# Two-layer graph network: relational sums, gated messages, GRU, two normalisations

A Trainium2 kernel in raw Bass, and a series of changes to it. Each change is traced through the code, then its result is given.

The kernel handles 6250 nodes as 49 blocks of 128 rows, taken four at a time as 13 quads, and 206250 edges as 124 groups. Layer 0 builds a table of node features times relation weights, gathers its rows per edge by indirect DMA and accumulates windowed sums into `sums_t`; `by_case` picks between a windowed path and a path that visits every window. The tensor engine transposes `sums_t` back to rows, the vector engine adds `x_rows`, and a row normalisation feeds the message and attention products of layer 1. A GRU in column chunks, a feature normalisation and a last row normalisation in `OUT_BATCHES` follow, with vector and scalar sharing the blocks of `node_rows` and sync storing one quad at a time. Each engine runs its own program, ordered by semaphores whose starting values stand for buffers that are free at the outset.

## The inputs

The reference program's inputs, by name, type and shape:

~~~text
x: float32 [6250, 128]
src: int32 [206250]
dst: int32 [206250]
edge_type_8: int32 [206250]
edge_weight: float32 [206250]
L0_gnn_rel_emb: float32 [8, 128, 128]
L1_gnn_W_msg: float32 [128, 128]
L1_gnn_b_msg: float32 [128]
L1_gnn_W_att: float32 [256, 1]
L1_gnn_b_att: float32 [1]
L1_gnn_W_ih: float32 [384, 128]
L1_gnn_b_ih: float32 [384]
L1_gnn_W_hh: float32 [384, 128]
L1_gnn_b_hh: float32 [384]
L1_gnn_gamma: float32 [128]
L1_gnn_beta: float32 [128]
~~~

## The kernel

This version passes the check below. Parts that the changes do not touch are left out, as marked.

~~~python
import concourse.bass as bass
from concourse import mybir
from contextlib import ExitStack
F32 = mybir.dt.float32
I32 = mybir.dt.int32
F16 = mybir.dt.float16
U32 = mybir.dt.uint32
ALU = mybir.AluOpType
ACT = mybir.ActivationFunctionType
AX = mybir.AxisListType
P = 128
NODES = 6250
FEAT = 128
RELS = 8
EDGES = 206250
EPS = 1e-5
TILES = 13
GROUP = TILES * P
GROUPS = -(-EDGES // GROUP)
LAST_EDGES = EDGES - (GROUPS - 1) * GROUP
SLOTS = 4
ROUNDS = GROUPS // SLOTS
WINDOW = 58
WINDOWS = -(-NODES // WINDOW)
BLOCKS = -(-NODES // P)
LAST_ROWS = NODES - (BLOCKS - 1) * P
PADDED = BLOCKS * P
SUM_COLS = PADDED + WINDOW
CHUNK = 448
CHUNKS = PADDED // CHUNK
MSG_ROW = FEAT + 1
MSG_ALL = FEAT + 2
PANEL = 8
PANELS = -(-GROUPS // PANEL)
LAST_PANEL = GROUPS - (PANELS - 1) * PANEL
CHUNK_BLOCKS = 7
COUNT_CHUNKS = BLOCKS // CHUNK_BLOCKS
BANK_BLOCKS = 8
BANKS = -(-BLOCKS // BANK_BLOCKS)
BANK_COLS = BANK_BLOCKS * WINDOW
PANEL_COLS = PANEL * WINDOW
TILE_WINDOW = 16
KEYS = BLOCKS * TILE_WINDOW
TILE_START = [min(max(round(P * NODES / EDGES * t) - 5, 0), WINDOW - TILE_WINDOW) for t in range(TILES)]
HOT_SLOTS = 4
WORDS = 6
ROWS_WORD = 4
COUNT_COLS = BLOCKS * WINDOW
NO_MATCH = -1.0
REL_TURN = 8
REL_TURNS = (BLOCKS - 1) // REL_TURN
BASE_TURN = 1
WORDS_TURN = 2
WORD_STORES = 4
QUAD = 4
QUAD_COLS = QUAD * P
QUADS = -(-BLOCKS // QUAD)
OUT_BATCHES = ((0, 4), (4, 8), (8, 11), (11, QUADS))
assert TILE_START[-1] + TILE_WINDOW == WINDOW and PANELS % 2 == 0 and COUNT_CHUNKS * CHUNK_BLOCKS == BLOCKS
assert GROUPS % WORD_STORES == 0 and REL_TURNS * REL_TURN + 1 == BLOCKS and ROUNDS * SLOTS == GROUPS and (BLOCKS - 1) % 4 == 0 and CHUNKS * CHUNK == PADDED
def build(nc, x, src, dst, edge_type, edge_weight, rel_emb, w_msg, b_msg, w_att, b_att, w_ih, b_ih,
          w_hh, b_hh, gamma, beta, out):
    ctx = ExitStack()
    with ctx:
        def sb(name, shape, dt=F32):
            return ctx.enter_context(nc.sbuf_tensor(name, shape, dt))
        def sem(name):
            return ctx.enter_context(nc.semaphore(name))
        rel_table = nc.dram_tensor("rel_table", (NODES, RELS * FEAT), F32, kind="Internal").ap()
        rel_table_rows = rel_table.rearrange("n (r f) -> (n r) f", r=RELS)
        count_table = nc.dram_tensor("count_table", (GROUPS, P, COUNT_COLS), F16, kind="Internal").ap()
        edge_table = nc.dram_tensor("edge_table", (P, GROUPS * WORDS * TILES), I32, kind="Internal").ap()
        msg_table = nc.dram_tensor("msg_table", (NODES, MSG_ROW), F32, kind="Internal").ap()
        ident = sb("ident", [P, P])
        ones = sb("ones", [P, P])
        window_iota_i = sb("window_iota_i", [P, WINDOW], I32)
        window_iota = sb("window_iota", [P, WINDOW])
        window_start_i = sb("window_start_i", [P, WINDOWS], I32)
        window_start = sb("window_start", [P, WINDOWS])
        eps = sb("eps", [P, 1])
        rel_w = sb("rel_w", [P, RELS, FEAT])
        table_w = sb("table_w", [P, MSG_ALL])
        table_bias = sb("table_bias", [P, MSG_ALL])
        att_dst = sb("att_dst", [P, 1])
# ... lines 85 to 120 left out
        stats = sb("stats", [P, BLOCKS, 6])
        norm = sb("norm", [P, 8, BLOCKS])
        bn_stats = sb("bn_stats", [P, CHUNKS, 6])
        bn = sb("bn", [P, 8])
# ... lines 125 to 149 left out
        psum = ctx.enter_context(nc.psum_tensor("psum", [P, 8, 512], F32))
# ... lines 151 to 183 left out
            def __init__(self, tag, slots):
                self.words_here = [sem(f"words_here_{tag}{s}") for s in range(slots)]
                self.rows_here = [sem(f"rows_here_{tag}{s}") for s in range(slots)]
                self.sigmoids_ready = sem(f"sigmoids_ready_{tag}")
                self.shifted = sem(f"shifted_{tag}")
                self.select_ready = sem(f"select_ready_{tag}")
                self.summed = sem(f"summed_{tag}")
                self.added = sem(f"added_{tag}")
# ... lines 192 to 206 left out
        sums_turned = sem("sums_turned")
        rows_added = sem("rows_added")
        row_stats = sem("row_stats")
        norm_step = [sem(f"norm_step{n}") for n in range(1 + len(OUT_BATCHES))]
        std_ready = [sem(f"std_ready{n}") for n in range(1 + len(OUT_BATCHES))]
        x1_rows_ready = sem("x1_rows_ready")
        x1_turned = sem("x1_turned")
        x1_copied = sem("x1_copied")
        msg_mm = sem("msg_mm")
        msg_biased = sem("msg_biased")
        msg_stored = [sem(f"msg_stored{s}") for s in range(4)]
        att_mm = sem("att_mm")
        att_copied = sem("att_copied")
        att_end_clear = sem("att_end_clear")
        gates_mm = sem("gates_mm")
        rz_ready = sem("rz_ready")
        n_input = sem("n_input")
        n_step = sem("n_step")
        n_ready = sem("n_ready")
        h_step = sem("h_step")
        h_ready = sem("h_ready")
        h_stats = sem("h_stats")
        bn_step = sem("bn_step")
        bn_std = sem("bn_std")
        bn_ready = sem("bn_ready")
        y_scaled = sem("y_scaled")
        y_turned = sem("y_turned")
        y_copied = sem("y_copied")
        y_stats = sem("y_stats")
        out_dve = sem("out_dve")
        out_act = sem("out_act")
        out_stored = sem("out_stored")
        block = ctx.enter_context(nc.Block())
        def bank_width(c):
            return min(BANK_BLOCKS, BLOCKS - c * BANK_BLOCKS) * WINDOW
        def over_blocks(engine, body):
            with engine.Fori(0, (BLOCKS - 1) // 4) as r:
                for s in range(4):
                    body(r * 4 + s, r, s)
            body(BLOCKS - 1, (BLOCKS - 1) // 4, 0)
        def quad_blocks(q):
            return range(q * QUAD, min((q + 1) * QUAD, BLOCKS))
        def quad_cols(q):
            return slice(q * QUAD_COLS, min((q + 1) * QUAD_COLS, PADDED))
        def quad_width(q):
            return len(quad_blocks(q)) * P
        def quad_rows(array, q):
            rows = array[q * QUAD_COLS:min((q + 1) * QUAD_COLS, NODES), :]
            blocks = len(quad_blocks(q))
            return rows.rearrange("(b p) f -> p b f", b=blocks), P if blocks > 1 else LAST_ROWS
        def rel_turns(engine, body, first, end):
            with engine.Fori(first, end) as turn:
                for s in range(REL_TURN):
                    body(turn * REL_TURN + s, turn, s)
        def load_edges(engine, to, array, here):
            full = (GROUPS - 1) * GROUP
            engine.dma_start(to[0:GROUPS - 1, :],
                             array[0:full].rearrange("(g e) -> g e", e=GROUP)).then_inc(here, 16)
            engine.dma_start(to[GROUPS - 1:GROUPS, 0:LAST_EDGES],
                             array[full:EDGES].rearrange("(g e) -> g e", g=1)).then_inc(here, 16)
        def msg_block(i):
            return row_space[:, columns(i, MSG_ALL)]
        def columns(i, width):
            return slice(i * width, (i + 1) * width) if isinstance(i, int) else bass.ds(i * width, width)
        def by_case(engine, windows_fit, every):
            case_value = engine.value_load(case_i[0:1, 0:1], min_val=0, max_val=1)
            with engine.If(case_value < 1):
                windows_fit()
            with engine.Else():
                every()
        def over_panels(engine, body):
            with engine.Fori(0, PANELS // 2 - 1) as turn:
                for parity in range(2):
                    body(turn * 2 + parity, turn, parity, PANEL)
            body(PANELS - 2, PANELS // 2 - 1, 0, PANEL)
            body(PANELS - 1, PANELS // 2 - 1, 1, LAST_PANEL)
        WORD_COLS = WORDS * TILES
        def load_words(sp, g, s, here):
            sp.dma_start(words[:, s, :, :].rearrange("p w t -> p (w t)"),
                         edge_table[:, columns(g, WORD_COLS)]).then_inc(here, 16)
        @block.sync
        def _(sp):
            def load_x(turn, half):
                first = turn * REL_TURN + half * 4
                sp.wait_ge(x_turned, first + 4)
                sp.dma_start(x_slots[:, half * 4:half * 4 + 4, :],
                             x[bass.ds(first * P, 4 * P), :].rearrange("(b p) f -> p b f", b=4))\
                  .then_inc(x_here[half], 16)
            def store_rows(i, turn, s):
                sp.wait_ge(rel_copied, i + 3)
                rows = LAST_ROWS if isinstance(i, int) and i == BLOCKS - 1 else P
                sp.dma_start(rel_table[bass.ds(i * P, rows), :], table_slots[0:rows, s % 4, :])\
                  .then_inc(rel_stored[s % 4], 16)
# ... lines 300 to 317 left out
            def words_layer0():
                with sp.Fori(0, ROUNDS) as r:
                    for s in range(SLOTS):
                        g = r * SLOTS + s
                        sp.wait_ge(one_window.added, g + 1)
                        load_words(sp, g, s, one_window.words_here[s])
            def words_all(layer):
                sems = all_windows[layer]
                def run():
                    with sp.Fori(0, GROUPS) as g:
                        sp.wait_ge(sems.added, g * WINDOWS + 1)
                        load_words(sp, g, 0, sems.words_here[0])
                return run
            by_case(sp, words_layer0, words_all(0))
            def counts_layer1():
                for s in range(2):
                    sp.wait_ge(counts_stored[s], 16 * (2 * ROUNDS + 1))
                def load_counts(k, turn, parity, groups):
                    for c in range(COUNT_CHUNKS):
                        sp.wait_ge(factors_ready, k * BLOCKS + (c + 1) * CHUNK_BLOCKS)
                        cols = slice(c * CHUNK_BLOCKS * WINDOW, (c + 1) * CHUNK_BLOCKS * WINDOW)
                        counts_from = count_table[bass.ds(k * PANEL, groups), :, cols]
                        sp.dma_start(counts[:, c, 0:groups, :], counts_from.rearrange("g p n -> p g n"))\
                          .then_inc(counts_here[c], 16)
                over_panels(sp, load_counts)
            def tables_layer1():
                sp.wait_ge(msg_biased, QUADS + 2)
                def store_messages(i, r, s):
                    rows = LAST_ROWS if isinstance(i, int) and i == BLOCKS - 1 else P
                    sp.dma_start(msg_table[bass.ds(i * P, rows), :], msg_block(i)[0:rows, 0:MSG_ROW])\
                      .then_inc(msg_stored[s], 16)
                over_blocks(sp, store_messages)
                words_all(1)()
            by_case(sp, counts_layer1, tables_layer1)
            for q in range(QUADS):
                sp.wait_ge(out_dve, q + 1)
                sp.wait_ge(out_act, min(q + 1, QUADS - 1))
                to, partitions = quad_rows(out, q)
                sp.dma_start(to, node_rows[0:partitions, quad_cols(q)].rearrange("p (b f) -> p b f", f=FEAT))\
                  .then_inc(out_stored, 16)
            sp.wait_ge(out_stored, 16 * QUADS)
        @block.gpsimd
        def _(pool):
            pool.memset(ident[:, :], 0.0).then_inc(ident_made, 1)
            pool.memset(ones[:, :], 1.0).then_inc(consts_made, 1)
            pool.memset(eps[:, :], EPS).then_inc(consts_made, 1)
            pool.wait_ge(ident_made, 1)
            pool.affine_select(out=ident[:, :], in_=ident[:, :], compare_op=ALU.not_equal, fill=1.0,
                               base=0, pattern=[[-1, P]], channel_multiplier=1).then_inc(ident_made, 1)
            for t in range(TILES):
                last = pool.memset(tile_starts[:, t:t + 1], float(TILE_START[t]))
            last.then_inc(starts_made, 1)
            pool.memset(base_row[:, :], 0).then_inc(base_clear, 1)
            pool.wait_ge(pads_set, 5)
            load_edges(pool, raw_src.bitcast(I32), src, raw_here)
            load_edges(pool, raw_type.bitcast(I32), edge_type, raw_here)
            load_edges(pool, raw_weight, edge_weight, raw_here)
            pool.dma_start(table_w[:, 0:FEAT], w_msg).then_inc(weights_here, 16)
            pool.dma_start(table_w[:, FEAT:MSG_ROW], w_att[0:FEAT, :]).then_inc(weights_here, 16)
            pool.dma_start(table_w[:, MSG_ROW:MSG_ALL], w_att[FEAT:2 * FEAT, :]).then_inc(weights_here, 16)
            pool.dma_start(att_dst[:, :], w_att[FEAT:2 * FEAT, :]).then_inc(weights_here, 16)
            pool.dma_start(table_bias[:, 0:FEAT],
                          b_msg.rearrange("(a f) -> a f", a=1).broadcast_to((P, b_msg.shape[0]))).then_inc(weights_here, 16)
# ... lines 381 to 403 left out
            pool.memset(sums_t[:, :], 0.0).then_inc(sums_clear, 1)
            def gather_group(table, width, plane, s, rows_here):
                pool.sem_inc(gathers_begun, 1)
                for t in range(TILES):
                    pool.indirect_dma_start(
                        out=gathered[:, s, t, 0:width], out_offset=None, in_=table,
                        in_offset=bass.IndirectOffsetOnAxis(ap=words[:, s, plane, t:t + 1].bitcast(U32),
                                                            axis=0)).then_inc(rows_here, 16)
            def gather_layer0():
                sems = one_window
                with pool.Fori(0, ROUNDS) as r:
                    for s in range(SLOTS):
                        pool.wait_ge(sems.words_here[s], (r + 1) * 16)
                        gather_group(rel_table_rows, FEAT, ROWS_WORD, s, sems.rows_here[s])
            def gather_all(layer, table, width):
                sems = all_windows[layer]
                def run():
                    with pool.Fori(0, GROUPS) as g:
                        pool.wait_ge(sems.words_here[0], (g + 1) * 16)
                        gather_group(table, width, ROWS_WORD + layer, 0, sems.rows_here[0])
                return run
            for s in range(4):
                pool.wait_ge(rel_stored[s], 16 * ((BLOCKS - 1) // 4 + (2 if s == 0 else 1)))
            pool.wait_ge(base_ready, 1)
            pool.wait_ge(consts_cast, 3)
            by_case(pool, gather_layer0, gather_all(0, rel_table_rows, FEAT))
            pool.wait_ge(rows_added, QUADS + 4)
            pool.memset(sums_t[:, :], 0.0).then_inc(sums_clear, 1)
            def q_windows():
                def fill(k, turn, parity, groups):
                    pool.wait_ge(sigmoids_ready, (k + 1) * BLOCKS)
                    for i in range(groups):
                        base = pool.value_load(base_row[0:1, bass.ds(k * PANEL + PANEL + i, 1)], min_val=0,
                                               max_val=NODES - 1)
                        last = pool.tensor_copy(q_panel[:, parity, i * WINDOW:(i + 1) * WINDOW],
                                                att_rows[:, bass.ds(base, WINDOW)])
                    last.then_inc(q_ready, 1)
                pool.wait_ge(att_copied, QUADS + 2)
                pool.wait_ge(att_end_clear, 1)
                over_panels(pool, fill)
            def gather_messages():
                for s in range(4):
                    pool.wait_ge(msg_stored[s], 16 * ((BLOCKS - 1) // 4 + (2 if s == 0 else 1)))
                gather_all(1, msg_table, MSG_ROW)()
            by_case(pool, q_windows, gather_messages)
        @block.scalar
        def _(act):
            act.sem_inc(rel_copied, 2)
            act.sem_inc(xt_copied, 2)
            act.sem_inc(x1_copied, 2)
            act.sem_inc(counts_out, 1)
            act.sem_inc(sigmoids_ready, 2 * BLOCKS)
            for s in range(2):
                act.sem_inc(counts_stored[s], 16)
            for s in range(4):
                act.sem_inc(rel_stored[s], 16)
                act.sem_inc(msg_stored[s], 16)
            act.dma_start(rel_w[:, :, :], rel_emb.rearrange("r f o -> f r o")).then_inc(rel_w_here, 16)
            def copy_xt(i, turn, s):
                act.wait_ge(x_turned, i + 9)
                act.wait_ge(rel_mm, i + 1)
                nc.scalar.activation(xt_slots[:, s % 2, :], psum[:, 2 + s % 2, 0:P], ACT.Copy)\
                  .then_inc(xt_copied, 1)
            def evacuate(i, turn, s):
                act.wait_ge(rel_mm, i + 3)
                act.wait_ge(rel_stored[s % 4], (turn * 2 + s // 4 + 1) * 16)
                nc.scalar.activation(table_slots[:, s % 4, :].rearrange("p (h m) -> p h m", h=2),
                                     psum[:, 4 + 2 * (s % 2):6 + 2 * (s % 2), :], ACT.Copy)\
                  .then_inc(rel_copied, 1)
            def both(i, turn, s):
                copy_xt(i + 1, turn, (s + 1) % REL_TURN)
                evacuate(i, turn, s)
# ... lines 476 to 485 left out
            def counts_layer0():
                with act.Fori(0, ROUNDS) as r:
                    for s in range(SLOTS):
                        g = r * SLOTS + s
                        act.wait_ge(hot_used, g * TILES + TILES + HOT_SLOTS)
                        act.wait_ge(counts_stored[s % 2], (r * 2 + s // 2 + 1) * 16)
                        for c in range(BANKS):
                            last = nc.scalar.activation(
                                counts_out_slots[:, s % 2, c * BANK_COLS:c * BANK_COLS + bank_width(c)],
                                psum[:, 1 + c, 0:bank_width(c)], ACT.Copy)
                        last.then_inc(counts_out, 1)
                        act.wait_ge(counts_out, g + 2)
                        act.dma_start(count_table[bass.ds(g, 1), :, :].rearrange("a p n -> (a p) n"),
                                      counts_out_slots[:, s % 2, :]).then_inc(counts_stored[s % 2], 16)
            def nothing():
                act.nop()
            act.wait_ge(base_ready, 1)
            act.wait_ge(x_pads_clear, 1)
            act.wait_ge(gathers_begun, 1)
            act.wait_ge(words_dve, TILES)
            last_quad = (QUADS - 1) * QUAD_COLS
            act.dma_start(x_rows[:, 0:last_quad].rearrange("p (b f) -> p b f", f=FEAT),
                          x[0:last_quad, :].rearrange("(b p) f -> p b f", p=P)).then_inc(x_rows_here, 16)
            act.dma_start(x_rows[0:LAST_ROWS, last_quad:PADDED], x[last_quad:NODES, :]).then_inc(x_rows_here, 16)
            by_case(act, counts_layer0, nothing)
            act.drain().then_inc(sweep_done[0], 1)
            act.wait_ge(norm_step[0], 5)
            nc.scalar.activation(norm[:, 5, :], norm[:, 4, :], ACT.Sqrt, bias=eps[:, 0:1])\
              .then_inc(std_ready[0], 1)
            def copy_att(q):
                act.wait_ge(att_mm, q + 1)
                nc.scalar.activation(att_rows[:, quad_cols(q)], psum[:, 6 + q % 2, 0:quad_width(q)], ACT.Copy)\
                  .then_inc(att_copied, 1)
            for q in range(QUADS):
                act.wait_ge(x1_turned, q + 1)
                nc.scalar.activation(nodes_t[:, quad_cols(q)], psum[:, q % 2, 0:quad_width(q)], ACT.Copy)\
                  .then_inc(x1_copied, 1)
                if q >= 2:
                    copy_att(q - 2)
            copy_att(QUADS - 2)
            copy_att(QUADS - 1)
            act.wait_ge(att_copied, QUADS + 2)
            act.wait_ge(att_end_clear, 1)
            def sigmoids_layer1():
                act.wait_ge(msg_biased, QUADS + 2)
                def squash(k, turn, parity, groups):
                    act.wait_ge(q_ready, k + 1)
                    for b in range(BLOCKS):
                        act.wait_ge(factors_used, k * BLOCKS + b + 1)
                        nc.scalar.activation(factors[:, b % CHUNK_BLOCKS, 0:groups * WINDOW],
                                             q_panel[:, parity, 0:groups * WINDOW], ACT.Sigmoid,
                                             bias=msg_rows[:, b, FEAT:MSG_ROW]).then_inc(sigmoids_ready, 1)
                over_panels(act, squash)
            def sigmoids_all():
                sems = all_windows[1]
                with act.Fori(0, GROUPS) as g:
                    with act.Fori(0, WINDOWS) as w:
                        act.wait_ge(sems.rows_here[0], (g + 1) * (16 * TILES))
                        act.wait_ge(sems.added, g * WINDOWS + w + 1)
                        for t in range(TILES):
                            last = nc.scalar.activation(
                                select[:, 0, t, :], att_rows[:, bass.ds(w * WINDOW, WINDOW)],
                                ACT.Sigmoid, bias=gathered[:, 0, t, FEAT:MSG_ROW])
                        last.then_inc(sems.sigmoids_ready, 1)
            by_case(act, sigmoids_layer1, sigmoids_all)
            def gates(j, half):
                act.wait_ge(gates_mm, j + 1)
                for gate in range(2):
                    nc.scalar.activation(gru[:, half, gate, :], psum[:, 4 * half + gate, 0:CHUNK],
                                         ACT.Sigmoid, bias=gate_bias[:, gate:gate + 1]).then_inc(rz_ready, 1)
                act.wait_ge(n_input, j + 1)
                nc.scalar.activation(gru[:, half, 3, :], gru[:, half, 2, :], ACT.Tanh, bias=b_ih_c[:, 2:3])\
                  .then_inc(n_ready, 1)
            with act.Fori(0, CHUNKS // 2) as r:
                for half in (1, 0):
                    gates(r * 2 + 1 - half, half)
            act.wait_ge(bn_step, 1)
            nc.scalar.activation(bn[:, 2:3], bn[:, 1:2], ACT.Sqrt, bias=eps[:, 0:1]).then_inc(bn_std, 1)
            act.wait_ge(bn_ready, 1)
            def scale_h(q):
                nc.scalar.activation(sums_t[:, quad_cols(q)], sums_t[:, quad_cols(q)], ACT.Identity,
                                     bias=bn[:, 6:7], scale=bn[:, 4:5]).then_inc(y_scaled, 1)
            def out_rows(n):
                first, end = OUT_BATCHES[n]
                blocks = slice(first * QUAD, min(end * QUAD, BLOCKS))
                act.wait_ge(norm_step[n + 1], 5)
                nc.scalar.activation(norm[:, 5, blocks], norm[:, 4, blocks], ACT.Sqrt, bias=eps[:, 0:1])\
                  .then_inc(std_ready[n + 1], 1)
                act.wait_ge(norm_step[n + 1], 7)
                for q in range(first, end):
                    for i in quad_blocks(q)[1::2]:
                        last = nc.scalar.activation(node_rows[:, columns(i, P)], node_rows[:, columns(i, P)],
                                                    ACT.Identity, bias=norm[:, 1, i:i + 1],
                                                    scale=norm[:, 6, i:i + 1])
                    if len(quad_blocks(q)) > 1:
                        last.then_inc(out_act, 1)
            scale_h(0)
            scale_h(1)
            for q in range(QUADS):
                if q + 2 < QUADS:
                    scale_h(q + 2)
                act.wait_ge(y_turned, q + 1)
                nc.scalar.activation(node_rows[:, quad_cols(q)], psum[:, q % 4, 0:quad_width(q)], ACT.Copy)\
                  .then_inc(y_copied, 1)
                for n, (first, end) in enumerate(OUT_BATCHES):
                    if q == min(end + 1, QUADS - 1):
                        out_rows(n)
        @block.tensor
        def _(pe):
            pe.sem_inc(rel_mm, 2)
            pe.sem_inc(x_turned, REL_TURN)
            pe.sem_inc(one_window.summed, 2)
            pe.sem_inc(hot_used, HOT_SLOTS)
            pe.sem_inc(factors_used, CHUNK_BLOCKS)
            def turn_x(i, turn, s):
                pe.wait_ge(x_here[s // 4], (turn + 1) * 16)
                pe.wait_ge(xt_copied, i + 1)
                nc.tensor.transpose(psum[:, 2 + s % 2, 0:P], x_slots[:, s, :], ident[:, :])\
                  .then_inc(x_turned, 1)
            def multiply_x(i, turn, s):
                pe.wait_ge(xt_copied, i + 3)
                pe.wait_ge(rel_copied, i + 1)
                for half in range(2):
                    last = nc.tensor.matmul(psum[:, 4 + 2 * (s % 2) + half, :], xt_slots[:, s % 2, :],
                                            rel_w[:, 4 * half:4 * half + 4, :].rearrange("p r o -> p (r o)"),
                                            start=True, stop=True)
                last.then_inc(rel_mm, 1)
            def both(i, turn, s):
                turn_x(i + 1, turn + (s + 1) // REL_TURN, (s + 1) % REL_TURN)
                multiply_x(i, turn, s)
# ... lines 616 to 651 left out
            def sum_group(s, half, bank, sems):
                for t in range(TILES):
                    last = nc.tensor.matmul(psum[:, bank, 0:WINDOW], gathered[:, s, t, 0:FEAT],
                                            select[:, half, t, :], start=(t == 0), stop=(t == TILES - 1))
                last.then_inc(sems.summed, 1)
# ... lines 657 to 669 left out
            def count_tile(t, slot):
                for c in range(BANKS):
                    blocks = min(BANK_BLOCKS, BLOCKS - c * BANK_BLOCKS)
                    to = psum[:, 1 + c, 0:BANK_COLS].rearrange("p (h w) -> p h w", h=BANK_BLOCKS)
                    keys = slice(c * BANK_BLOCKS * TILE_WINDOW, (c * BANK_BLOCKS + blocks) * TILE_WINDOW)
                    last = nc.tensor.matmul(
                        to[:, 0:blocks, TILE_START[t]:TILE_START[t] + TILE_WINDOW], lo_hot[:, slot, :],
                        key_hot[:, slot, keys].rearrange("p (h w) -> p h w", h=blocks),
                        start=(t == 0), stop=(t == TILES - 1), skip_group_check=True)
                last.then_inc(hot_used, 1)
            def products_layer1():
                pe.wait_ge(msg_biased, QUADS + 2)
                def multiply(k, turn, parity, groups):
                    pe.wait_ge(panel_added, k * PANEL + 1)
                    for b in range(BLOCKS):
                        pe.wait_ge(factors_ready, (k + 1) * BLOCKS + b + 1)
                        nc.tensor.matmul(psum[:, parity, 0:groups * WINDOW], msg_rows[:, b, 0:FEAT],
                                         factors[:, b % CHUNK_BLOCKS, 0:groups * WINDOW],
                                         start=(b == 0), stop=(b == BLOCKS - 1)).then_inc(factors_used, 1)
                over_panels(pe, multiply)
            def sum_all(layer):
                sems = all_windows[layer]
                def run():
                    with pe.Fori(0, GROUPS) as g:
                        with pe.Fori(0, WINDOWS) as w:
                            pe.wait_ge(sems.rows_here[0], (g + 1) * (16 * TILES))
                            pe.wait_ge(sems.select_ready, g * WINDOWS + w + 1)
                            sum_group(0, 0, 0, sems)
                return run
            by_case(pe, products_layer0, sum_all(0))
            def turn_quad(q, bank, blocks_from):
                for n, i in enumerate(quad_blocks(q)):
                    last = nc.tensor.transpose(psum[:, bank, n * P:(n + 1) * P],
                                               blocks_from[:, columns(i, P)], ident[:, :])
                return last
            pe.wait_ge(sweep_done[0], 2)
            for q in range(QUADS):
                pe.wait_ge(rows_added, q + 1)
                turn_quad(q, q % 4, sums_t).then_inc(sums_turned, 1)
            def multiply_x1(q):
                pe.wait_ge(x1_copied, q + 3)
                pe.wait_ge(msg_biased, q + 1)
                for n, i in enumerate(quad_blocks(q)):
                    last = nc.tensor.matmul(
                        psum[:, 2 + 2 * (q % 2) + n // 2, n % 2 * MSG_ALL:(n % 2 + 1) * MSG_ALL],
                        nodes_t[:, columns(i, P)], table_w[:, :], start=True, stop=True)
                last.then_inc(msg_mm, 1)
                pe.wait_ge(att_copied, q + 1)
                nc.tensor.matmul(psum[:, 6 + q % 2, 0:quad_width(q)], att_dst_rep[:, :],
                                 nodes_t[:, quad_cols(q)], start=True, stop=True).then_inc(att_mm, 1)
            pe.wait_ge(rep_ready, 1)
            for q in range(QUADS):
                pe.wait_ge(x1_rows_ready, q + 1)
                pe.wait_ge(x1_copied, q + 1)
                turn_quad(q, q % 2, node_rows).then_inc(x1_turned, 1)
                if q >= 1:
                    multiply_x1(q - 1)
            multiply_x1(QUADS - 1)
            by_case(pe, products_layer1, sum_all(1))
            def gate_products(j, half, first):
# ... lines 730 to 743 left out
            with pe.Fori(1, CHUNKS // 2) as r:
                for half in (1, 0):
                    gate_products(r * 2 + 1 - half, half, False)
            for q in range(QUADS):
                pe.wait_ge(y_scaled, q + 1)
                pe.wait_ge(y_copied, q + 1)
# ... lines 750 to 755 left out
        def _(dve):
            v = nc.vector
            dve.sem_inc(rows_added, 4)
            dve.sem_inc(msg_biased, 2)
            dve.sem_inc(att_copied, 2)
            dve.sem_inc(h_ready, 2)
            dve.sem_inc(y_copied, 4)
            dve.sem_inc(one_window.select_ready, 2)
            dve.sem_inc(one_window.added, SLOTS)
            dve.sem_inc(factors_ready, BLOCKS)
            dve.sem_inc(panel_added, 1)
            for layer in range(2):
                dve.sem_inc(all_windows[layer].added, 1)
            tail = slice(LAST_EDGES, GROUP)
            v.memset(x_rows[:, (QUADS - 1) * QUAD_COLS:PADDED], 0.0).then_inc(x_pads_clear, 1)
            v.memset(table_bias[:, MSG_ROW:MSG_ALL], 0.0).then_inc(bias_clear, 1)
            v.memset(raw_dst_big.bitcast(I32)[96:P, tail], 1 << 20).then_inc(pads_set, 1)
# ... lines 773 to 775 left out
            v.memset(raw_weight[96:P, tail], 0.0).then_inc(pads_set, 1)
            g = slice(0, GROUPS)
            steps = [0]
            def step(*instructions):
                for instruction in instructions:
                    instruction.then_inc(prep_step, 1)
                steps[0] += len(instructions)
                dve.wait_ge(prep_step, steps[0])
            def tiles(raw):
                return raw[g, :].rearrange("g (t e) -> g t e", t=TILES)
            starts = tile_starts[g, :]
            dve.wait_ge(dst_here, 4 * 16)
            dve.wait_ge(starts_made, 1)
            step(v.tensor_reduce(lo[g, 0:TILES], tiles(raw_dst_big.bitcast(I32)), AX.X, ALU.min),
                 v.tensor_reduce(hi[g, :], tiles(raw_dst.bitcast(I32)), AX.X, ALU.max))
            step(v.tensor_reduce(lo[g, TILES:TILES + 1], lo[g, 0:TILES], AX.X, ALU.min),
                 v.tensor_sub(hi[g, :], hi[g, :], starts),
                 v.tensor_sub(low_miss[g, :], starts, lo[g, 0:TILES]))
# ... lines 794 to 844 left out
            def select_tile(layer, t, s, half, places):
                if layer == 0:
                    return v.tensor_scalar(select[:, half, t, :], window_iota[:, :], places[:, t:t + 1],
                                           words_f[:, s, 1, t:t + 1], ALU.is_equal, ALU.mult)
                return v.scalar_tensor_tensor(select[:, half, t, :], window_iota[:, :], places[:, t:t + 1],
                                              select[:, half, t, :], ALU.is_equal, ALU.mult)
            def add_window(entry, columns_from, added, done):
                base = dve.value_load(base_row[0:1, bass.ds(entry, 1)], min_val=0, max_val=NODES - 1)
                dve.wait_ge(added, done)
                to = sums_t[:, bass.ds(base, WINDOW)]
                v.tensor_add(to, to, columns_from).then_inc(added, 1)
            def layer0():
                sems = one_window
                def select_group(g, r, s):
                    dve.wait_ge(sems.words_here[s], (r + 1) * 16)
                    dve.wait_ge(sems.summed, g + 1)
                    for t in range(TILES):
                        last = select_tile(0, t, s, s % 2, words_f[:, s, 0, :])
                    last.then_inc(sems.select_ready, 1)
# ... lines 864 to 881 left out
            def layer1():
                v.memset(psum[:, 1, 0:PANEL_COLS], 0.0).then_inc(sums_clear, 1)
                dve.wait_ge(sums_clear, 3)
                def scale(k, turn, parity, groups):
                    for b in range(BLOCKS):
                        c = b // CHUNK_BLOCKS
                        factor = factors[:, b % CHUNK_BLOCKS, 0:groups * WINDOW]\
                            .rearrange("p (g w) -> p g w", g=groups)
                        cols = slice(b % CHUNK_BLOCKS * WINDOW, (b % CHUNK_BLOCKS + 1) * WINDOW)
                        if b % CHUNK_BLOCKS == 0:
                            dve.wait_ge(counts_here[c], (k + 1) * 16)
# ... lines 893 to 896 left out
                def add_before(k, i, bank):
                    if i == 0:
                        dve.wait_ge(factors_used, k * BLOCKS + CHUNK_BLOCKS)
                    add_window(k * PANEL + i, psum[:, bank, i * WINDOW:(i + 1) * WINDOW], panel_added,
                               k * PANEL + i + 1)
# ... lines 902 to 929 left out
            def quad_stats(q, done):
                for i in quad_blocks(q):
                    last = v.bn_stats(stats[:, i, :], node_rows[:, columns(i, P)])
                last.then_inc(done, 1)
            dve.wait_ge(x_rows_here, 32)
            for q in range(QUADS):
                dve.wait_ge(sums_turned, q + 1)
                v.tensor_add(node_rows[:, quad_cols(q)], x_rows[:, quad_cols(q)],
                             psum[:, q % 4, 0:quad_width(q)]).then_inc(rows_added, 1)
                if q >= 1:
                    dve.wait_ge(rows_added, q + 4)
                    quad_stats(q - 1, row_stats)
            dve.wait_ge(rows_added, QUADS + 4)
            quad_stats(QUADS - 1, row_stats)
            def normalisers(n, first, end, quads_done):
                sems = norm_step[n]
                b = slice(first * QUAD, min(end * QUAD, BLOCKS))
                dve.wait_ge(quads_done, end)
                v.tensor_add(norm[:, 1, b], stats[:, b, 1], stats[:, b, 4]).then_inc(sems, 1)
                v.tensor_sub(norm[:, 2, b], stats[:, b, 1], stats[:, b, 4]).then_inc(sems, 1)
                v.tensor_add(norm[:, 3, b], stats[:, b, 2], stats[:, b, 5]).then_inc(sems, 1)
                dve.wait_ge(sems, 3)
                v.tensor_scalar(norm[:, 0, b], norm[:, 1, b], 0.5, None, ALU.mult)
                v.tensor_scalar(norm[:, 3, b], norm[:, 3, b], 1.0 / FEAT, None, ALU.mult)
                v.scalar_tensor_tensor(norm[:, 7, b], norm[:, 2, b], 0.25, norm[:, 2, b], ALU.mult, ALU.mult)\
                 .then_inc(sems, 1)
                dve.wait_ge(sems, 4)
                v.tensor_add(norm[:, 4, b], norm[:, 7, b], norm[:, 3, b]).then_inc(sems, 1)
                dve.wait_ge(std_ready[n], 1)
                v.reciprocal(norm[:, 6, b], norm[:, 5, b]).then_inc(sems, 1)
                dve.wait_ge(sems, 6)
                v.scalar_tensor_tensor(norm[:, 1, b], norm[:, 0, b], -1.0, norm[:, 6, b], ALU.mult, ALU.mult)\
                 .then_inc(sems, 1)
            normalisers(0, 0, QUADS, row_stats)
            def x1_rows(q):
                for i in quad_blocks(q):
                    last = v.tensor_scalar(node_rows[:, columns(i, P)], node_rows[:, columns(i, P)],
                                           norm[:, 0, i:i + 1], norm[:, 6, i:i + 1],
                                           ALU.subtract, ALU.mult)
                last.then_inc(x1_rows_ready, 1)
            def bias_messages(q):
                dve.wait_ge(msg_mm, q + 1)
                blocks = quad_blocks(q)
                for n in range(0, len(blocks), 2):
                    pair = min(2, len(blocks) - n)
                    cols = slice(blocks[n] * MSG_ALL, (blocks[n] + pair) * MSG_ALL)
                    last = v.tensor_add(
                        row_space[:, cols].rearrange("p (b m) -> p b m", b=pair),
                        psum[:, 2 + 2 * (q % 2) + n // 2, 0:pair * MSG_ALL].rearrange("p (b m) -> p b m", b=pair),
                        table_bias[:, :].rearrange("p (b m) -> p b m", b=1).broadcast_to((P, pair, MSG_ALL)))
                last.then_inc(msg_biased, 1)
            for q in range(QUADS):
                x1_rows(q)
                if q >= 3:
                    bias_messages(q - 3)
            for q in range(QUADS - 3, QUADS):
                bias_messages(q)
            v.memset(att_rows[:, PADDED:SUM_COLS], 0.0).then_inc(att_end_clear, 1)
# ... lines 988 to 1021 left out
            v.tensor_sub(bn[:, 6:7], beta_c[:, :], bn[:, 5:6]).then_inc(bn_ready, 1)
            for n, (first, end) in enumerate(OUT_BATCHES):
                for q in range(first, end):
                    dve.wait_ge(y_copied, q + 5)
                    quad_stats(q, y_stats)
                normalisers(n + 1, first, end, y_stats)
                dve.wait_ge(norm_step[n + 1], 7)
                for q in range(first, end):
                    for i in quad_blocks(q)[::2]:
                        last = v.tensor_scalar(node_rows[:, columns(i, P)], node_rows[:, columns(i, P)],
                                               norm[:, 0, i:i + 1], norm[:, 6, i:i + 1],
                                               ALU.subtract, ALU.mult)
                    last.then_inc(out_dve, 1)
INPUTS = ["x", "src", "dst", "edge_type_8", "edge_weight", "L0_gnn_rel_emb", "L1_gnn_W_msg",
          "L1_gnn_b_msg", "L1_gnn_W_att", "L1_gnn_b_att", "L1_gnn_W_ih", "L1_gnn_b_ih",
          "L1_gnn_W_hh", "L1_gnn_b_hh", "L1_gnn_gamma", "L1_gnn_beta"]
def kernel(**inputs):
# ... lines 1039 to 1044 left out
    for name in INPUTS:
        a = np.ascontiguousarray(inputs[name])
        arrays[f"in_{name}"] = a
        args.append(nc.dram_tensor(f"in_{name}", a.shape, mb.dt.from_np(a.dtype), kind="ExternalInput").ap())
    out = nc.dram_tensor("out", (NODES, FEAT), F32, kind="ExternalOutput").ap()
# ... lines 1050 to 1053 left out
~~~

## The check

Each version is built for the chip and then run in the instruction-level simulator with its race detector on. The run must end, and the outputs must be finite and agree with the reference within bounds. A version can fail by a data race (a PSUM bank conflict among them), a semaphore race, a deadlock, NaN or inf, wrong values, a read of memory that it has not written, or a refusal by the build. The simulator fills memory that was never written with NaN and refuses most reads of bytes that still belong to an earlier tile.

## Change 1, to the kernel above

~~~diff
--- before.py
+++ after.py
@@ -55,7 +55,7 @@
 QUAD = 4
 QUAD_COLS = QUAD * P
 QUADS = -(-BLOCKS // QUAD)
-OUT_BATCHES = ((0, 4), (4, 8), (8, 11), (11, QUADS))
+OUT_BATCHES = ((0, 5), (5, 10), (10, QUADS))
 assert TILE_START[-1] + TILE_WINDOW == WINDOW and PANELS % 2 == 0 and COUNT_CHUNKS * CHUNK_BLOCKS == BLOCKS
 assert GROUPS % WORD_STORES == 0 and REL_TURNS * REL_TURN + 1 == BLOCKS and ROUNDS * SLOTS == GROUPS and (BLOCKS - 1) % 4 == 0 and CHUNKS * CHUNK == PADDED
 def build(nc, x, src, dst, edge_type, edge_weight, rel_emb, w_msg, b_msg, w_att, b_att, w_ih, b_ih,
~~~

The change regroups the closing normalisation's quads in `OUT_BATCHES` from four batches into three, which moves the points at which the scalar engine calls `out_rows`. Two things are to be checked: whether every `y_copied` increment behind a batch's `norm_step[n + 1]` is issued before `out_rows(n)` waits, and whether `out_dve` and `out_act` still cover each quad of `node_rows` before its store.

`QUADS` is 13, and `dve.sem_inc(y_copied, 4)` puts 4 under the scalar engine's 13 copies. Within a batch `dve.wait_ge(y_copied, q + 5)` peaks at the batch's last quad, so batches ending at 5, 10 and 13 need 9, 14 and 17. The test `q == min(end + 1, QUADS - 1)` calls `out_rows` at q = 6, 11 and 12, behind 7, 12 and 13 copies, which bring the count to 11, 16 and 17. Every increment needed stands ahead of the call, and `out_rows` raises `std_ready[n + 1]` before its wait for 7.

The batches take quads 0–4, 5–9 and 10–12 without gap, and `norm` columns 0:20, 20:40 and 40:49. Vector raises `out_dve` on the last even block of each quad, 13 times; scalar raises `out_act` on the last odd block of the 12 four-block quads. The Trainium skill's PSUM page calls both queues strict FIFO, with attached updates firing on completion. Quad 12 is block 48 alone, vector's, so `min(q + 1, QUADS - 1)` covers every store.

Verdict: it passes the check.

Result: the version passed the check.

## Change 2, to the kernel above

~~~diff
--- before.py
+++ after.py
@@ -427,7 +427,7 @@
             pool.wait_ge(base_ready, 1)
             pool.wait_ge(consts_cast, 3)
             by_case(pool, gather_layer0, gather_all(0, rel_table_rows, FEAT))
-            pool.wait_ge(rows_added, QUADS + 4)
+            pool.wait_ge(rows_added, QUADS + 2)
             pool.memset(sums_t[:, :], 0.0).then_inc(sums_clear, 1)
             def q_windows():
                 def fill(k, turn, parity, groups):
@@ -509,9 +509,11 @@
             act.dma_start(x_rows[0:LAST_ROWS, last_quad:PADDED], x[last_quad:NODES, :]).then_inc(x_rows_here, 16)
             by_case(act, counts_layer0, nothing)
             act.drain().then_inc(sweep_done[0], 1)
-            act.wait_ge(norm_step[0], 5)
-            nc.scalar.activation(norm[:, 5, :], norm[:, 4, :], ACT.Sqrt, bias=eps[:, 0:1])\
-              .then_inc(std_ready[0], 1)
+            def deviations(n, batch):
+                blocks = slice(batch[0] * QUAD, min(batch[1] * QUAD, BLOCKS))
+                act.wait_ge(norm_step[n], 5)
+                nc.scalar.activation(norm[:, 5, blocks], norm[:, 4, blocks], ACT.Sqrt, bias=eps[:, 0:1])\
+                  .then_inc(std_ready[n], 1)
             def copy_att(q):
                 act.wait_ge(att_mm, q + 1)
                 nc.scalar.activation(att_rows[:, quad_cols(q)], psum[:, 6 + q % 2, 0:quad_width(q)], ACT.Copy)\
~~~

The change lowers the `rows_added` count that gpsimd awaits before clearing `sums_t`, and replaces the scalar engine's inline square root with a function, `deviations`. Two things are to be checked: whether the memset of `sums_t` starts only after every `turn_quad` transpose has read it, and whether `std_ready[0]` reaches the 1 that `normalisers` awaits.

`QUADS` is 13, so the new wait asks for 15. `dve.sem_inc(rows_added, 4)` supplies 4, and vector adds one per quad behind `dve.wait_ge(sums_turned, q + 1)`; the add of quad 10 makes 15. That add awaited `sums_turned` at 11, which vouches for the transposes of quads 0–10. The transposes of quad 11 wait for `rows_added` at 12, which the add of quad 7 supplies, and those of quad 12 wait for 13. Neither is behind the value 15. `pool.memset(sums_t[:, :], 0.0)` writes every column, including 5632–6143, which quad 11's transposes read. Gpsimd can zero them before or during that read.

The square root that raised `std_ready[0]` now sits inside `deviations`, and the scalar program from that definition to `@block.tensor`, printed whole, never calls it. `normalisers(0, 0, QUADS, row_stats)` would therefore stall at `dve.wait_ge(std_ready[n], 1)`. This second fault is met later: that call follows the adds of quads 11 and 12, while the memset is released at 15.

Verdict: it fails with a data race.

Result: the version failed with a data race.

~~~text
RaceCondition: Single-core race (core 0)
WRITE(node_space) without proper synchronization with prior op READ(node_space) which is PE instruction #13174, but this WRITE is only synchronized with PE instructions through #13173.
Prior Instruction I-3741 :  PE Matmult wait:S[rows_added]>=12 out=[dt.float32@psum_set+1536:[[4096, 128], [1, 128]]] in=[dt.float32@ident_set:[[128, 128], [1, 128]], dt.float32@node_space_set+11904:[[12602, 128], [1, 128]]] start_tensor_calc=True stop_tensor_calc=True is_transpose=True tile_size=(128, 128) tile_position=(0, 0) 
Current Instruction I-874 :  PL Memset wait:S[rows_added]>=15 out=[dt.float32@node_space_set+6272:[[12602, 128], [1, 6330]]] mode=Const constant=0  update:S[sums_clear]++1
~~~

## Change 3, to the kernel above

~~~diff
--- before.py
+++ after.py
@@ -351,7 +351,7 @@
             by_case(sp, counts_layer1, tables_layer1)
             for q in range(QUADS):
                 sp.wait_ge(out_dve, q + 1)
-                sp.wait_ge(out_act, min(q + 1, QUADS - 1))
+                sp.wait_ge(out_act, q + 1)
                 to, partitions = quad_rows(out, q)
                 sp.dma_start(to, node_rows[0:partitions, quad_cols(q)].rearrange("p (b f) -> p b f", f=FEAT))\
                   .then_inc(out_stored, 16)
@@ -579,6 +579,8 @@
                                                     scale=norm[:, 6, i:i + 1])
                     if len(quad_blocks(q)) > 1:
                         last.then_inc(out_act, 1)
+                    else:
+                        act.sem_inc(out_act, 1)
             scale_h(0)
             scale_h(1)
             for q in range(QUADS):
~~~

The change makes the sync engine await `out_act` at `q + 1` for every quad, and adds an `act.sem_inc` for the single-block last quad. Two things are to be checked: whether each `out_act` value awaited implies that the activations on that quad's `node_rows` have completed, and whether `out_act` reaches `QUADS` so that the last store is issued.

In the batch `(11, QUADS)`, quad 11 holds blocks 44–47, and scalar takes 45 and 47; the activation on 47 carries the twelfth `last.then_inc(out_act, 1)`. Quad 12 is block 48 alone, so the new `else` issues `act.sem_inc(out_act, 1)` straight behind it, with no wait between. The Trainium skill's PSUM page says that semaphore operations run on the sequencer, which waits only until earlier instructions are dispatched, while an update attached to an engine instruction fires on completion.

With `out_act` at 11, the bare increment can therefore make 12 while the activation on block 47 is still writing columns 6016–6143. Sync's wait for quad 11 is for exactly 12, and of quad 11 `out_dve` at 12 speaks only for blocks 44 and 46. The store may read block 47 unfinished, so the value 12 does not imply that quad 11 is complete.

The total does reach `QUADS`: twelve attached increments and one bare one make 13, so the last store is issued. The fault is the wait at quad 11.

Verdict: it fails with a semaphore race.

Result: the version failed with a semaphore race.

~~~text
SemaphoreRace: SP (I-565) waits for semaphore $225 out_act >= 12, which can be met by Activation (I-2657) (incremented it to 12) and also by Activation (I-2658) (incremented it to 13): on hardware the wait may pass after either.
~~~
